# A change to a kernel

A Trainium2 kernel in raw Bass for eight cores. Each change is traced through the code before it is run; then its result is given, and at the end why.

## The inputs

From the reference program:

~~~python
kernel_name = 'mk_recurrent_d1_jaxref_1024_52b56f'
~~~

The reference program's inputs, by name, type and shape, before any split over the cores:

~~~text
L0_attn_x: float32 [8, 2048, 1024]
L0_attn_Wq: float32 [16, 1024, 64]
L0_attn_Wk: float32 [16, 1024, 64]
L0_attn_Wv: float32 [16, 1024, 64]
L0_attn_gn_weight: float32 [1024]
L0_attn_gn_bias: float32 [1024]
L0_attn_Wout: float32 [1024, 1024]
L0_ffn_router_weight: float32 [16, 1024]
L0_ffn_router_bias: float32 [16]
L0_ffn_w_gate: float32 [16, 512, 1024]
L0_ffn_w_up: float32 [16, 512, 1024]
L0_ffn_w_down: float32 [16, 1024, 512]
~~~

## The kernel

This version passes the check below. Parts that the changes do not touch are left out, as marked.

~~~python
import math
import contextlib
import numpy as np
import concourse.bass as bass
import concourse.mybir as mybir
import concourse.bass_utils as _bu
from concourse.bass_utils import run_bass_kernel_spmd
if not getattr(_bu, "_ldw_patched", False):
    _orig_run_command = _bu.run_command
    def _run_command_ldw(cmd, *a, **kw):
        try:
            cmd = ["--enable-ldw-opt=true" if c == "--enable-ldw-opt=false" else c
# ... lines 13 to 20 left out
U32 = mybir.dt.uint32
AF = mybir.ActivationFunctionType
ALU = mybir.AluOpType
AX = mybir.AxisListType
D = 1024
L = 2048
NH = 16
NP = 8
NT = 16
NE = 16
NK = 8
# ... lines 32 to 37 stand in the diff
C_ID, C_US, C_BLK = 0, 128, 256
C_KD = 384
C_THR = 392
# ... lines 41 to 50 stand in the diff
    x_d = nc.dram_tensor("x", [L, D], F32, kind="ExternalInput").ap()
    xT_d = nc.dram_tensor("xT", [D, L], F32, kind="ExternalInput").ap()
    wv_d = nc.dram_tensor("wv", [128, NK * D], F32, kind="ExternalInput").ap()
    wqk_d = nc.dram_tensor("wqk", [NP * 128, NK * 256], F32, kind="ExternalInput").ap()
    wout_d = nc.dram_tensor("wout", [128, NK * D], F32, kind="ExternalInput").ap()
    wrt_d = nc.dram_tensor("wrt", [128, 128], F32, kind="ExternalInput").ap()
# ... lines 57 to 59 left out
    wg_d = nc.dram_tensor("wg", [NE * 128, 4096], F32, kind="ExternalInput").ap()
    wu_d = nc.dram_tensor("wu", [NE * 128, 4096], F32, kind="ExternalInput").ap()
    wd_d = nc.dram_tensor("wd", [NE * 128, 4096], F32, kind="ExternalInput").ap()
# ... lines 63 to 69 stand in the diff
        PS = es.enter_context(nc.psum_tensor("parena", [128, 4096], F32))
        PSB = PS.bitcast(BF16)
        def sem(name):
            return es.enter_context(nc.semaphore(name))
        def af(off, w):
            return AR[:, off:off + w]
        def ab(off, w):
            return AR[:, off:off + w].bitcast(BF16)
        def bank(b, w=512, o=0):
            return PS[:, b * 512 + o:b * 512 + o + w]
        def bankb(b, w=1024, o=0):
            return PSB[:, b * 1024 + o:b * 1024 + o + w]
        XNT, VV, OT, ST, MISC = 0, 8192, 16384, 24576, 49152
# ... lines 83 to 86 left out
        xr = [af(OT + i * 1024, 1024) for i in range(8)]
        xn = [ab(ST + t * 512, 512) for t in range(NT)]
# ... lines 89 to 94 stand in the diff
        am = [[ab(46592 + i * 512 + h * 256, 256) for h in range(2)] for i in range(2)]
        sb = [ab(47616 + i * 256, 256) for i in range(2)]
        sp = [af(48128 + i * 256, 256) for i in range(2)]
        rawfm = AR[0:16, OT + 6144:OT + 8192]
        MK, G0, G1, RK = [af(OT + 5120 + i * 256, 256) for i in range(4)]
        INCL, X1, SLOT, QQ = [af(OT + 4096 + i * 256, 256) for i in range(4)]
        sg0 = [ST + 6144 * s for s in range(NS)]
# ... lines 102 to 114 stand in the diff
        xf = [af(32768 + i * 1024, 1024) for i in range(4)]
        sz = [af(36864 + i * 1024, 1024) for i in range(2)]
# ... lines 117 to 119 left out
        cst = af(o, NCST)
        o += NCST
        identb = ab(o, 64)
        ones = af(o + 64, 128)
        wrt = af(o + 192, 128)
# ... lines 125 to 127 left out
        MV = af(o, 32)
        STT = [af(o + 32 + i * 12, 12) for i in range(2)]
# ... lines 130 to 161 stand in the diff
        d_yg = [sem(f"d_yg{i}") for i in range(4)]
        d_xf = [sem(f"d_xf{i}") for i in range(4)]
        d_out = [sem(f"d_out{i}") for i in range(3)]
# ... lines 165 to 183 stand in the diff
        def _(sync):
            def load_mq(hp):
                sync.dma_start(out=mq[hp % 2], in_=mq_d[hp]).then_inc(d_mq[hp % 2], 16)
            def load_xt(k):
# ... lines 188 to 238 stand in the diff
            for t in range(NT):
                sync.wait_ge(v_f, t + 1)
                sync.dma_start(out=out_d[t * 128:(t + 1) * 128, :], in_=of[t % 3]).then_inc(d_out[t % 3], 16)
                if t + 4 < NT:
                    sync.dma_start(out=xf[t % 4], in_=x_d[(t + 4) * 128:(t + 5) * 128, :]).then_inc(d_xf[t % 4], 16)
            sync.wait_ge(d_out[0], 16 * 6)
            sync.wait_ge(d_out[1], 16 * 5)
# ... lines 246 to 296 stand in the diff
                    gpsimd.wait_ge(t_z, t - 3)
                for j in range(4):
                    gpsimd.indirect_dma_start(
                        out=yg[t % 4][j], out_offset=None, in_=y_d,
                        in_offset=bass.IndirectOffsetOnAxis(ap=SLI[:, t * 4 + j:t * 4 + j + 1], axis=0)
                    ).then_inc(d_yg[t % 4], 16)
        @block.tensor
        def _(tensor):
            def xn_transposes(t):
                tensor.wait_ge(v_xn, t + 1)
                if t >= 2:
                    tensor.wait_ge(a_xt, t - 1)
                for k in range(NK):
                    mm = tensor.transpose(bankb(t % 2, 128, k * 128), xn[t][:, k * 128:(k + 1) * 128], identb)
                mm.then_inc(t_T, 1)
# ... lines 312 to 322 stand in the diff
                tensor.wait_ge(d_xt[k % 2], 16 * (k // 2 + 1))
                for q in range(4):
# ... lines 325 to 340 stand in the diff
                hp, g = i // 4, i % 4
                if i == 0:
                    tensor.wait_ge(a_xt, NT)
                if g == 0:
                    tensor.wait_ge(d_wqk[hp], 16)
# ... lines 346 to 398 left out
            def incs(i):
# ... lines 400 to 403 left out
                for c in range(4):
                    for h in range(2):
                        mm = tensor.matmul(PS[h * 64:(h + 1) * 64, 2560 + c * 64:2560 + (c + 1) * 64],
                                           ktk[i % 2][:, c * 128 + h * 64:c * 128 + (h + 1) * 64],
                                           vt[g * 4 + c][:, hp * 128 + h * 64:hp * 128 + (h + 1) * 64],
                                           start=True, stop=True)
# ... lines 410 to 418 stand in the diff
                mm.then_inc(t_cs, 1)
            def prefix():
# ... lines 421 to 426 stand in the diff
                if i + 1 < NI:
                    q_project(i + 1)
                if i < NI:
                    k_turn(i)
                    scores(i)
                if i + 1 < NI:
# ... lines 433 to 452 stand in the diff
                s, r = i % NS, i // NS
                tensor.wait_ge(d_wu[s], 16 * (r + 1))
# ... lines 455 to 461 stand in the diff
                tensor.wait_ge(v_h, i + 1)
# ... lines 463 to 469 stand in the diff
                tensor.wait_ge(d_wd[s], 16 * (r + 1))
                tensor.wait_ge(v_ht, i + 1)
                if i >= 1:
                    tensor.wait_ge(a_ye, i)
                    tensor.wait_ge(v_ye, i)
                for q in range(4):
                    for h in range(2):
                        mm = tensor.matmul(bank(3 + h), ht[i % 2][:, q * 128:(q + 1) * 128],
                                           wd[s][:, q * 1024 + h * 512:q * 1024 + (h + 1) * 512],
                                           start=(q == 0), stop=(q == 3))
# ... lines 480 to 501 stand in the diff
                    down(i - 1)
# ... lines 503 to 541 left out
        def _(vector):
            cnt = {"own": 0}
            def own(ins):
                ins.then_inc(v_own, 1)
                cnt["own"] += 1
            def tt(out, a, b, op):
                own(vector.tensor_tensor(out, a, b, op=op))
            def ts(out, a, s1, op0, s2=None, op1=ALU.bypass):
                if s2 is None:
                    own(vector.tensor_scalar(out=out, in0=a, scalar1=s1, scalar2=None, op0=op0))
                else:
                    own(vector.tensor_scalar(out=out, in0=a, scalar1=s1, scalar2=s2, op0=op0, op1=op1))
            def done():
                vector.wait_ge(v_own, cnt["own"])
            def ce(a):
# ... lines 557 to 566 stand in the diff
                    vector.wait_ge(d_x[t % 8], 16 * (t // 8 + 1))
# ... lines 568 to 620 left out
            def rt_logits():
# ... lines 622 to 628 left out
                vector.tensor_tensor(ce(SIG), ce(G1), RST[:, :, None].broadcast_to([128, 16, 16]),
                                     op=ALU.mult).then_inc(v_lg, 1)
            def rt_groups():
# ... lines 632 to 645 stand in the diff
                done()
# ... lines 647 to 657 left out
                done()
# ... lines 659 to 685 stand in the diff
                done()
# ... lines 687 to 692 left out
                tt(ce(COMB), ce(G0), WS[:, :, None].broadcast_to([128, 16, 16]), ALU.mult)
# ... lines 694 to 700 stand in the diff
                   thr[:, None, :].broadcast_to([128, 16, 16]), ALU.is_gt)
# ... lines 702 to 713 left out
            def rt_pick(j, src, dst):
                g = G0 if j % 2 else G1
                own(vector.scalar_tensor_tensor(out=g, in0=QQ, scalar=float(j + 1), in1=src,
                                                op0=ALU.is_equal, op1=ALU.mult))
# ... lines 718 to 729 stand in the diff
                done()
# ... lines 731 to 738 left out
                vector.tensor_copy(IDX, EQ).then_inc(v_idx, 1)
            def routing(i):
                if i == 1:
                    rt_logits()
                if i == 2:
# ... lines 744 to 771 stand in the diff
                    states(i - 1)
# ... lines 773 to 782 left out
            def gn_finish():
# ... lines 784 to 796 left out
                vector.tensor_tensor(biasb, gnb, gbias, op=ALU.subtract).then_inc(v_gb, 1)
# ... lines 798 to 800 left out
                own(vector.memset(orow[0:1, :], 1.0))
# ... lines 802 to 815 stand in the diff
                    vector.wait_ge(t_y, i - 1)
                vector.tensor_copy(ht[i % 2], bankb(2, 512)).then_inc(v_ht, 1)
# ... lines 818 to 836 left out
            for t in range(NT):
# ... lines 838 to 841 left out
                vector.tensor_tensor(t1[t % 2], PS[:, (t % 2) * 1024:(t % 2 + 1) * 1024], sz[t % 2],
                                     op=ALU.mult).then_inc(v_t1, 1)
# ... lines 844 to 846 left out
                    vector.wait_ge(d_out[t % 3], 16 * (t // 3))
# ... lines 848 to 854 stand in the diff
                    scalar.activation(STD[:, t:t + 1], MV[:, 2 * t + 1:2 * t + 2], AF.Sqrt,
                                      bias=epsv[:, 0:1]).then_inc(a_sq, 1)
                if 1 <= t <= NT:
                    u = t - 1
                    scalar.wait_ge(t_T, u + 1)
                    scalar.copy(xnT_all[:, :, u * 128:(u + 1) * 128],
                                bankb(u % 2).rearrange("p (k l) -> p k l", l=128)).then_inc(a_xt, 1)
# ... lines 862 to 872 left out
            def kt_evict(i):
# ... lines 874 to 877 left out
                scalar.activation(ktk[i % 2], bankb(2, 512), AF.Copy, scale=kdec[:, hp:hp + 1]).then_inc(a_kt, 1)
            def sb_copy(i):
                scalar.wait_ge(v_sp, i + 1)
# ... lines 881 to 887 stand in the diff
                scalar.copy(s3[64:128, :, 64:128], p3[64:128]).then_inc(a_sb, 1)
            def o_evict(i):
                hp, g = i // 4, i % 4
                scalar.wait_ge(t_o, i + 1)
# ... lines 892 to 897 stand in the diff
            scalar.wait_ge(v_xn, NT)
            scalar.copy(rawfm, PS[0:16, 2048:4096]).then_inc(a_raw, 1)
            k_evict(0)
            for i in range(NI + 1):
# ... lines 902 to 908 left out
                if i + 1 < NI:
# ... lines 910 to 935 stand in the diff
                    scalar.wait_ge(v_t1, t - 1)
                scalar.activation(sz[t % 2], PS[:, 2048 + (t % 2) * 1024:2048 + (t % 2 + 1) * 1024],
                                  AF.Silu).then_inc(a_z, 1)
# ... lines 939 to 944 left out
def _host_constants():
    idx = np.arange(128)
    cst = np.zeros((128, NCST), np.float64)
# ... lines 948 to 950 left out
    for hp in range(NP):
        cst[:, C_KD + hp] = GAMMA[hp] ** (127.0 - idx)
    cst[:, C_THR:C_THR + 16] = 128.0 * np.arange(16)
# ... lines 954 to 962 stand in the diff
        mq[hp, :, 0:128] = np.where(idx[:, None] <= idx[None, :], (g ** -(idx + 1.0))[:, None], 0.0)
        mq[hp, :, 128:256] = (g ** (idx + 1.0) / 8.0)[None, :]
    return cst.astype(np.float32), mq.astype(np.float32)
def kernel(L0_attn_x, L0_attn_Wq, L0_attn_Wk, L0_attn_Wv, L0_attn_gn_weight,
           L0_attn_gn_bias, L0_attn_Wout, L0_ffn_router_weight, L0_ffn_router_bias,
           L0_ffn_w_gate, L0_ffn_w_up, L0_ffn_w_down):
    def f32(a):
        return np.ascontiguousarray(np.asarray(a), dtype=np.float32)
    x = f32(L0_attn_x)
    B = x.shape[0]
    wq, wk, wv = [f32(w).transpose(1, 0, 2).reshape(D, D) for w in (L0_attn_Wq, L0_attn_Wk, L0_attn_Wv)]
# ... lines 974 to 980 stand in the diff
        "rbias": f32(np.broadcast_to(f32(L0_ffn_router_bias).reshape(1, 16), (128, 16))),
# ... lines 982 to 998 left out
~~~

## The check

Each version is built for the chip and then run in the instruction-level simulator with its race detector on. The run must end, and the outputs must be finite and agree with the reference within bounds. A version can fail by a data race, a semaphore race, a deadlock, NaN or inf, wrong values, a read of memory that it has not written, or a refusal by the build. The simulator fills memory that was never written with NaN and refuses most reads of bytes that still belong to an earlier tile. The race detector takes semaphore waits and drains, with what follows from them, as order. Queue order serves between TensorE's matmuls and transposes, except in the row-tile case below; on another engine it does not order a compute instruction's write after an earlier compute instruction's read, whatever the distance. It also counts as data races, when nothing orders them, two engines on one PSUM bank and 32-partition quadrant, reads included; two matmuls from different row tiles of one tiling mode into one bank and quadrant; and two Pool instructions in which different Q7 cores both read or both write the same 16 partitions, the cores being counted from each operand's start partition. A wait on an engine's compute instruction covers its earlier compute instructions. Most reads of SBUF or PSUM bytes last written under another tensor's name are refused, padding included.

## Change 1, to the kernel above

~~~diff
--- before.py
+++ after.py
@@ -32,6 +32,8 @@
 NB = 79
 NS = 4
 PER = 20
+NX = 6
+NY = 5
 EPS = 1e-5
 GAMMA = [1.0 - 2.0 ** (-5 - math.floor(8 * (2 * hp) / NH)) for hp in range(NP)]
 G128 = [float(np.float32(g ** 128)) for g in GAMMA]
@@ -41,10 +43,9 @@
 C_BIO = 408
 C_PID = 488
 C_B4 = 490
-C_B16 = 494
 C_RC = 512
-C_RE = 768
-NCST = 1024
+C_IO = 768
+NCST = 896
 ARENA_W = 53120
 def build_program():
     nc = bass.Bass("TRN2", target_bir_lowering=False)
@@ -63,7 +64,7 @@
     cst_d = nc.dram_tensor("cst", [128, NCST], F32, kind="ExternalInput").ap()
     mq_d = nc.dram_tensor("mq", [NP, 128, 256], F32, kind="ExternalInput").ap()
     out_d = nc.dram_tensor("out", [L, D], F32, kind="ExternalOutput").ap()
-    xs_d = nc.dram_tensor("xs", [80 * 128, D], BF16, kind="Internal").ap()
+    xn_d = nc.dram_tensor("xnr", [L, D], BF16, kind="Internal").ap()
     y_d = nc.dram_tensor("y", [NB * 128, D], BF16, kind="Internal").ap()
     with contextlib.ExitStack() as es:
         AR = es.enter_context(nc.sbuf_tensor("arena", [128, ARENA_W], F32))
@@ -89,6 +90,11 @@
         wv = ab(32768, 4096)
         wqk = [ab(36864 + hp * 1024, 1024) for hp in range(NP)]
         xtr = [af(45056 + i * 2048, 2048) for i in range(2)]
+        oha = [ab(48640 + i * 256, 256) for i in range(2)]
+        ohb = [ab(OT + 6144 + i * 320, 320) for i in range(2)]
+        M8 = af(OT + 6784, 128)
+        BIG = af(OT + 4096, 1280)
+        EB, EQ = af(OT + 6912, 80), af(OT + 6992, 80)
         qd = [ab(45056 + i * 256, 256) for i in range(2)]
         kf = [ab(45568 + i * 256, 256) for i in range(2)]
         ktk = [ab(46080 + i * 256, 256) for i in range(2)]
@@ -102,13 +108,12 @@
         wg = [ab(o, 2048) for o in sg0]
         wu = [ab(o + 2048, 2048) for o in sg0]
         wd = [ab(o + 4096, 2048) for o in sg0]
-        xb = [ab(i * 512, 512) for i in range(4)]
-        sgf = [af(2048 + i * 512, 512) for i in range(2)]
-        hb = [ab(3072 + i * 256, 256) for i in range(2)]
-        ht = [ab(3584 + i * 256, 256) for i in range(2)]
-        yb = [ab(4096 + i * 512, 512) for i in range(4)]
-        brow = ab(6144, 512)
-        orow = ab(6656, 64)
+        xrow = [ab(i * 512, 512) for i in range(NX)]
+        xb = [ab(3072 + i * 512, 512) for i in range(2)]
+        sgf = af(4096, 512)
+        hb = ab(4608, 256)
+        ht = [ab(4864 + i * 256, 256) for i in range(2)]
+        yb = [ab(5376 + i * 512, 512) for i in range(NY)]
         wout = ab(VV, 4096)
         dg = [ab(VV + 4096 + i * 64, 64) for i in range(64)]
         yg = [[ab(ST + i * 2048 + j * 512, 512) for j in range(4)] for i in range(4)]
@@ -130,32 +135,35 @@
         STD, RST, epsv = af(o + 56, 16), af(o + 72, 16), af(o + 88, 1)
         o += 96
         SIG, SEL, SEL2, COMB = [af(o + i * 256, 256) for i in range(4)]
-        zer = ab(o + 256, 512)
+        brow = ab(o + 256, 512)
+        orow = ab(o + 768, 64)
         o += 1024
         T2, GR, GM, M9 = [af(o + i * 64, 64) for i in range(4)]
-        SL, WJ = af(o + 256, 64), af(o + 320, 64)
+        SL, WJ, LO, HI = [af(o + 256 + i * 64, 64) for i in range(4)]
+        o += 128
         SLI = af(o + 384, 64).bitcast(U32)
-        EB, EQ = af(o + 448, 80), af(o + 528, 80)
-        IDX = af(o + 608, 80).bitcast(U32)
-        WS, NM, BEND, BB = [af(o + 688 + i * 16, 16) for i in range(4)]
-        o += 752
+        IDX = af(o + 448, 80).bitcast(U32)
+        WS, NM, BEND, BB, NEED = [af(o + 528 + i * 16, 16) for i in range(5)]
+        o += 608
+        TOK = af(o, 80).bitcast(U32)
+        o += 80
         SUMS, SQS, ST16 = af(o, 32), af(o + 32, 32), af(o + 64, 16)
         gmean, gvar, gstd, grst, gscale, gbias = [af(o + 80 + i * 8, 8) for i in range(6)]
         biasb = ab(o + 128, 4)
         ident, ustr, blk = cst[:, 0:128], cst[:, 128:256], cst[:, 256:384]
         kdec = cst[:, C_KD:C_KD + 8]
         thr, bio, pid = cst[:, C_THR:C_THR + 16], cst[:, C_BIO:C_BIO + 80], cst[:, C_PID:C_PID + 1]
-        base4, base16 = cst[:, C_B4:C_B4 + 4], cst[:, C_B16:C_B16 + 16]
-        rst_c, rst_e = cst[:, C_RC:C_RC + 256], cst[:, C_RE:C_RE + 256]
+        base4 = cst[:, C_B4:C_B4 + 4]
+        rst, iot = cst[:, C_RC:C_RC + 256], cst[:, C_IO:C_IO + 128]
         mtok = MV[:, 0:32:2]
         d_cst = sem("d_cst")
         d_x = [sem(f"d_x{i}") for i in range(8)]
         d_xt = [sem(f"d_xt{i}") for i in range(2)]
         d_mq = [sem(f"d_mq{i}") for i in range(2)]
-        d_z, d_wv, d_sc, d_wo = sem("d_z"), sem("d_wv"), sem("d_sc"), sem("d_wo")
+        d_id, d_wv, d_xn, d_wo = sem("d_id"), sem("d_wv"), sem("d_xn"), sem("d_wo")
         d_wqk = [sem(f"d_wqk{i}") for i in range(NP)]
-        d_xb = [sem(f"d_xb{i}") for i in range(4)]
-        d_ys = [sem(f"d_ys{i}") for i in range(4)]
+        d_xr = [sem(f"d_xr{i}") for i in range(NX)]
+        d_ys = [sem(f"d_ys{i}") for i in range(NY)]
         d_wg = [sem(f"d_wg{i}") for i in range(NS)]
         d_wu = [sem(f"d_wu{i}") for i in range(NS)]
         d_wd = [sem(f"d_wd{i}") for i in range(NS)]
@@ -165,19 +173,21 @@
         t_T, t_V, t_R, t_rt, t_cs = sem("t_T"), sem("t_V"), sem("t_R"), sem("t_rt"), sem("t_cs")
         t_q, t_k, t_kt, t_sc, t_o, t_inc = (sem("t_q"), sem("t_k"), sem("t_kt"), sem("t_sc"), sem("t_o"),
                                             sem("t_inc"))
-        t_pf, t_gn, t_br = sem("t_pf"), sem("t_gn"), sem("t_br")
+        t_pf, t_tok, t_gn, t_br, t_xt = sem("t_pf"), sem("t_tok"), sem("t_gn"), sem("t_br"), sem("t_xt")
         t_g, t_u, t_ht, t_y, t_s, t_z = (sem("t_g"), sem("t_u"), sem("t_ht"), sem("t_y"), sem("t_s"),
                                          sem("t_z"))
         v_ini, v_st, v_rc, v_xn, v_q, v_m, v_sp = (sem("v_ini"), sem("v_st"), sem("v_rc"), sem("v_xn"),
                                                    sem("v_q"), sem("v_m"), sem("v_sp"))
         v_own, v_lg, v_sel, v_sl, v_idx, v_wj = (sem("v_own"), sem("v_lg"), sem("v_sel"), sem("v_sl"),
                                                  sem("v_idx"), sem("v_wj"))
+        v_eps, v_one, v_sbz = sem("v_eps"), sem("v_one"), sem("v_sbz")
+        v_oh, v_tok = sem("v_oh"), sem("v_tok")
         v_h, v_ht, v_ye, v_s16, v_gv, v_gb, v_wo, v_dg = (sem("v_h"), sem("v_ht"), sem("v_ye"), sem("v_s16"),
                                                           sem("v_gv"), sem("v_gb"), sem("v_wo"), sem("v_dg"))
         v_t1, v_f = sem("v_t1"), sem("v_f")
         a_sq, a_xt, a_v, a_raw, a_sig = sem("a_sq"), sem("a_xt"), sem("a_v"), sem("a_raw"), sem("a_sig")
         a_k, a_kt, a_sb, a_o, a_gs = sem("a_k"), sem("a_kt"), sem("a_sb"), sem("a_o"), sem("a_gs")
-        a_sg, a_ye, a_br, a_z = sem("a_sg"), sem("a_ye"), sem("a_br"), sem("a_z")
+        a_sg, a_ye, a_br, a_z, a_xb = sem("a_sg"), sem("a_ye"), sem("a_br"), sem("a_z"), sem("a_xb")
         block = es.enter_context(nc.Block())
         NI = 32
         @block.sync
@@ -188,51 +198,37 @@
                 if k >= 2:
                     sync.wait_ge(t_R, k - 1)
                 sync.dma_start(out=xtr[k % 2], in_=xT_d[k * 128:(k + 1) * 128, :]).then_inc(d_xt[k % 2], 16)
-            def zero_fill(i):
-                sync.dma_start(out=xs_d[i * 2048:(i + 1) * 2048, :].rearrange("(b p) c -> p b c", p=128),
-                               in_=zer[:, None, :].broadcast_to([128, 16, D])).then_inc(d_z, 16)
-            for t in range(2):
+            sync.dma_start(out=xr[0], in_=x_d[0:128, :]).then_inc(d_x[0], 16)
+            sync.dma_start(out=cst[:, 0:128], in_=cst_d[:, 0:128]).then_inc(d_id, 16)
+            for t in range(1, 4):
                 sync.dma_start(out=xr[t], in_=x_d[t * 128:(t + 1) * 128, :]).then_inc(d_x[t], 16)
-            sync.dma_start(out=cst, in_=cst_d).then_inc(d_cst, 16)
+            load_xt(0)
             sync.dma_start(out=wrt, in_=wrt_d).then_inc(d_cst, 16)
+            for t in range(4, 8):
+                sync.dma_start(out=xr[t], in_=x_d[t * 128:(t + 1) * 128, :]).then_inc(d_x[t], 16)
+            load_xt(1)
             sync.dma_start(out=rbias, in_=rbias_d).then_inc(d_cst, 16)
             sync.dma_start(out=gnw, in_=gnw_d).then_inc(d_cst, 16)
             sync.dma_start(out=gnb, in_=gnb_d).then_inc(d_cst, 16)
-            for t in range(2, 8):
-                sync.dma_start(out=xr[t], in_=x_d[t * 128:(t + 1) * 128, :]).then_inc(d_x[t], 16)
-            load_xt(0)
-            load_xt(1)
+            sync.dma_start(out=cst[:, 128:NCST], in_=cst_d[:, 128:NCST]).then_inc(d_cst, 16)
             load_mq(0)
             load_mq(1)
-            for t in range(8, NT):
-                sync.wait_ge(v_xn, t - 7)
-                sync.dma_start(out=xr[t - 8], in_=x_d[t * 128:(t + 1) * 128, :]).then_inc(d_x[t - 8], 16)
-            sync.wait_ge(v_ini, 4)
-            for k in range(2, NK):
-                load_xt(k)
-                if k < 7:
-                    zero_fill(k - 2)
+            for t in range(NT):
+                sync.wait_ge(v_xn, t + 1)
+                sync.dma_start(out=xn_d[t * 128:(t + 1) * 128, :], in_=xn[t]).then_inc(d_xn, 16)
+                if t + 8 < NT:
+                    sync.dma_start(out=xr[t], in_=x_d[(t + 8) * 128:(t + 9) * 128, :]).then_inc(d_x[t], 16)
+                if t >= 3 and t % 2 == 1 and t // 2 + 1 < NK:
+                    load_xt(t // 2 + 1)
             for hp in range(2, NP):
                 sync.wait_ge(v_m, 8 * (hp - 1))
                 load_mq(hp)
-            def load_xb(i):
-                r, s = i // NS, i % NS
-                b = PER * s + r
-                sync.dma_start_transpose(out=xb[i % 4].rearrange("p (k t) -> p k t", t=128),
-                                         in_=xs_d[b * 128:(b + 1) * 128, :]).then_inc(d_xb[i % 4], 16)
-            sync.wait_ge(d_sc, 64 * 16)
-            sync.wait_ge(t_k, NI)
-            for i in range(4):
-                load_xb(i)
             for i in range(NB):
-                if i >= 1 and i + 3 < NB:
-                    sync.wait_ge(t_u, i)
-                    load_xb(i + 3)
                 r, s = i // NS, i % NS
                 b = PER * s + r
                 sync.wait_ge(a_ye, i + 1)
                 sync.wait_ge(v_ye, i + 1)
-                sync.dma_start(out=y_d[b * 128:(b + 1) * 128, :], in_=yb[i % 4]).then_inc(d_ys[i % 4], 16)
+                sync.dma_start(out=y_d[b * 128:(b + 1) * 128, :], in_=yb[i % NY]).then_inc(d_ys[i % NY], 16)
             sync.wait_ge(t_y, NB)
             for t in range(4):
                 sync.dma_start(out=xf[t], in_=x_d[t * 128:(t + 1) * 128, :]).then_inc(d_xf[t], 16)
@@ -246,51 +242,70 @@
             sync.wait_ge(d_out[2], 16 * 5)
         @block.gpsimd
         def _(gpsimd):
-            for i in range(2):
-                gpsimd.dma_start(out=wv[:, i * 4096:(i + 1) * 4096],
-                                 in_=wv_d[:, i * 4096:(i + 1) * 4096]).then_inc(d_wv, 16)
+            gpsimd.dma_start(out=wv[:, 0:4096], in_=wv_d[:, 0:4096]).then_inc(d_wv, 16)
+            gpsimd.wait_ge(d_x[1], 16)
+            gpsimd.dma_start(out=wv[:, 4096:8192], in_=wv_d[:, 4096:8192]).then_inc(d_wv, 16)
             for hp in range(NP):
+                gpsimd.wait_ge(v_xn, min(2 * hp + 2, NT))
                 gpsimd.dma_start(out=wqk[hp], in_=wqk_d[hp * 128:(hp + 1) * 128, :]).then_inc(d_wqk[hp], 16)
-            gpsimd.wait_ge(v_xn, NT)
-            gpsimd.wait_ge(d_z, 80)
-            gpsimd.wait_ge(v_sl, 1)
-            for c in range(NT):
-                for j in range(4):
-                    gpsimd.indirect_dma_start(
-                        out=xs_d, out_offset=bass.IndirectOffsetOnAxis(ap=SLI[:, c * 4 + j:c * 4 + j + 1], axis=0),
-                        in_=xn[c], in_offset=None).then_inc(d_sc, 16)
             lim = gpsimd.to_reg(NE * 128 - 1)
             def gather(dst, src, col, done):
                 gpsimd.indirect_dma_start(
                     out=dst, out_offset=None, in_=src,
                     in_offset=bass.IndirectOffsetOnAxis(ap=IDX[:, col:col + 1], axis=0),
                     bounds_check=lim, oob_is_err=False).then_inc(done, 16)
-            gpsimd.wait_ge(v_idx, 1)
-            for i in range(NB):
+            def rows(i):
                 r, s = i // NS, i % NS
                 b = PER * s + r
-                if i == 0:
-                    gpsimd.wait_ge(d_sc, 64 * 16)
-                if i == 1:
-                    gpsimd.wait_ge(t_V, 2 * NT)
-                if i == 2:
-                    gpsimd.wait_ge(t_k, 24)
-                if i == 3:
-                    gpsimd.wait_ge(t_o, NI)
-                    gpsimd.wait_ge(a_sb, NI)
-                if i >= 4:
-                    gpsimd.wait_ge(t_g, i - 3)
+                gpsimd.indirect_dma_start(
+                    out=xrow[i % NX], out_offset=None, in_=xn_d,
+                    in_offset=bass.IndirectOffsetOnAxis(ap=TOK[:, b:b + 1], axis=0)).then_inc(d_xr[i % NX], 16)
+            gpsimd.wait_ge(v_idx, 1)
+            gpsimd.wait_ge(t_V, 2 * NT)
+            gpsimd.wait_ge(d_xn, 16 * NT)
+            gather(wg[0], wg_d, 0, d_wg[0])
+            gpsimd.wait_ge(d_wg[0], 16)
+            gather(wu[0], wu_d, 0, d_wu[0])
+            gpsimd.wait_ge(d_wu[0], 16)
+            gather(wd[0], wd_d, 0, d_wd[0])
+            gpsimd.wait_ge(d_wd[0], 16)
+            gather(wg[1], wg_d, PER, d_wg[1])
+            gpsimd.wait_ge(d_wg[1], 16)
+            gather(wu[1], wu_d, PER, d_wu[1])
+            gpsimd.wait_ge(d_wu[1], 16)
+            gather(wd[1], wd_d, PER, d_wd[1])
+            gpsimd.wait_ge(d_wd[1], 16)
+            gpsimd.wait_ge(t_k, 24)
+            gather(wg[2], wg_d, 2 * PER, d_wg[2])
+            gpsimd.wait_ge(d_wg[2], 16)
+            gather(wu[2], wu_d, 2 * PER, d_wu[2])
+            gpsimd.wait_ge(d_wu[2], 16)
+            gpsimd.wait_ge(v_tok, 1)
+            gpsimd.wait_ge(t_k, NI)
+            for i in range(NX):
+                rows(i)
+            gather(wd[2], wd_d, 2 * PER, d_wd[2])
+            gpsimd.wait_ge(t_o, NI)
+            gpsimd.wait_ge(a_sb, NI)
+            gather(wg[3], wg_d, 3 * PER, d_wg[3])
+            gather(wu[3], wu_d, 3 * PER, d_wu[3])
+            gather(wd[3], wd_d, 3 * PER, d_wd[3])
+            gpsimd.dma_start(out=wout, in_=wout_d).then_inc(d_wo, 16)
+            for i in range(4, NB):
+                r, s = i // NS, i % NS
+                b = PER * s + r
+                if i + 2 < NB:
+                    gpsimd.wait_ge(t_xt, i + 3 - NX)
+                    rows(i + 2)
+                gpsimd.wait_ge(t_g, i - 3)
                 gather(wg[s], wg_d, b, d_wg[s])
-                if i >= 4:
-                    gpsimd.wait_ge(t_u, i - 3)
+                gpsimd.wait_ge(t_u, i - 3)
                 gather(wu[s], wu_d, b, d_wu[s])
-                if i >= 4:
-                    gpsimd.wait_ge(t_y, i - 3)
+                gpsimd.wait_ge(t_y, i - 3)
                 gather(wd[s], wd_d, b, d_wd[s])
-                if i == 3:
-                    gpsimd.dma_start(out=wout, in_=wout_d).then_inc(d_wo, 16)
-            for q in range(4):
-                gpsimd.wait_ge(d_ys[q], 16 * ((NB - q + 3) // 4))
+            gpsimd.wait_ge(v_sl, 1)
+            for q in range(NY):
+                gpsimd.wait_ge(d_ys[q], 16 * ((NB - q + NY - 1) // NY))
             gpsimd.wait_ge(t_y, NB)
             for t in range(NT):
                 if t >= 4:
@@ -312,11 +327,13 @@
             def v_project(t):
                 tensor.wait_ge(a_xt, t + 1)
                 for h in range(2):
+                    if t == 0:
+                        tensor.wait_ge(d_wv, 16 * (h + 1))
                     if t >= 1:
                         tensor.wait_ge(a_v, 2 * (t - 1) + h + 1)
                     for k in range(NK):
                         mm = tensor.matmul(bank(2 + h), xnT[k][:, t * 128:(t + 1) * 128],
-                                           wv[:, k * 1024 + h * 512:k * 1024 + (h + 1) * 512],
+                                           wv[:, h * 4096 + k * 512:h * 4096 + (k + 1) * 512],
                                            start=(k == 0), stop=(k == NK - 1))
                     mm.then_inc(t_V, 1)
             def route(k):
@@ -325,16 +342,14 @@
                     mm = tensor.matmul(PS[0:16, (4 + q) * 512:(5 + q) * 512], wrt[:, k * 16:(k + 1) * 16],
                                        xtr[k % 2][:, q * 512:(q + 1) * 512], start=(k == 0), stop=(k == NK - 1))
                 mm.then_inc(t_R, 1)
-            tensor.wait_ge(v_ini, 4)
+            tensor.wait_ge(v_ini, 1)
             for t in range(NT + 1):
                 if t < NT:
                     xn_transposes(t)
-                if t == 1:
-                    tensor.wait_ge(d_wv, 32)
                 if t >= 1:
                     v_project(t - 1)
                 if t == 2:
-                    tensor.wait_ge(d_cst, 80)
+                    tensor.wait_ge(d_cst, 16)
                 if t >= 2 and t % 2 == 0:
                     route(t // 2 - 1)
             def q_project(i):
@@ -410,9 +425,11 @@
                 mm.then_inc(t_inc, 1)
             def raw_turn():
                 tensor.wait_ge(a_raw, 1)
+                tensor.wait_ge(d_cst, 80)
                 for c in range(NT):
                     mm = tensor.transpose(bank(7, 16, c * 16), rawfm[:, c * 128:(c + 1) * 128], ident[0:16, 0:16])
                 mm.then_inc(t_rt, 1)
+                tensor.wait_ge(v_one, 1)
                 for k in range(NK):
                     mm = tensor.matmul(bank(7, 16, 256), ones, wrt[:, k * 16:(k + 1) * 16],
                                        start=(k == 0), stop=(k == NK - 1))
@@ -421,6 +438,15 @@
                 tensor.wait_ge(v_sel, 1)
                 tensor.matmul(bank(7, 256), ustr, SEL2, start=True, stop=True)
                 tensor.matmul(bank(7, 256, 256), ones, SEL2, start=True, stop=True).then_inc(t_pf, 1)
+            def token_table(c):
+                tensor.wait_ge(v_oh, c + 1)
+                if c == 0:
+                    tensor.wait_ge(v_sl, 1)
+                for j in range(4):
+                    mm = tensor.matmul(bank(7, 160), oha[c % 2][:, j * 128:(j + 1) * 128],
+                                       ohb[c % 2][:, j * 160:(j + 1) * 160],
+                                       start=(c == 0 and j == 0), stop=(c == NT - 1 and j == 3))
+                mm.then_inc(t_tok, 1)
             q_project(0)
             k_project(0)
             for i in range(NI + 1):
@@ -433,20 +459,30 @@
                     k_project(i + 1)
                 if i == 0:
                     raw_turn()
-                if i == 13:
+                if i == 7:
                     prefix()
+                if 13 <= i < 21:
+                    token_table(2 * i - 26)
+                    token_table(2 * i - 25)
                 if i >= 1:
                     outs(i - 1)
                 if i < NI:
                     incs(i)
+            def x_turn(i):
+                tensor.wait_ge(d_xr[i % NX], 16 * (i // NX + 1))
+                if i >= 1:
+                    tensor.wait_ge(a_xb, i)
+                for k in range(NK):
+                    mm = tensor.transpose(bankb(5, 128, k * 128), xrow[i % NX][:, k * 128:(k + 1) * 128], identb)
+                mm.then_inc(t_xt, 1)
             def gate(i):
                 s, r = i % NS, i // NS
-                tensor.wait_ge(d_xb[i % 4], 16 * (i // 4 + 1))
+                tensor.wait_ge(a_xb, i + 1)
                 tensor.wait_ge(d_wg[s], 16 * (r + 1))
                 if i >= 1:
                     tensor.wait_ge(a_sg, i)
                 for k in range(NK):
-                    mm = tensor.matmul(bank(0), xb[i % 4][:, k * 128:(k + 1) * 128],
+                    mm = tensor.matmul(bank(0), xb[i % 2][:, k * 128:(k + 1) * 128],
                                        wg[s][:, k * 512:(k + 1) * 512], start=(k == 0), stop=(k == NK - 1))
                 mm.then_inc(t_g, 1)
             def up(i):
@@ -455,7 +491,7 @@
                 if i >= 1:
                     tensor.wait_ge(v_h, i)
                 for k in range(NK):
-                    mm = tensor.matmul(bank(1), xb[i % 4][:, k * 128:(k + 1) * 128],
+                    mm = tensor.matmul(bank(1), xb[i % 2][:, k * 128:(k + 1) * 128],
                                        wu[s][:, k * 512:(k + 1) * 512], start=(k == 0), stop=(k == NK - 1))
                 mm.then_inc(t_u, 1)
             def h_turn(i):
@@ -463,7 +499,7 @@
                 if i >= 1:
                     tensor.wait_ge(v_ht, i)
                 for q in range(4):
-                    mm = tensor.transpose(bankb(2, 128, q * 128), hb[i % 2][:, q * 128:(q + 1) * 128], identb)
+                    mm = tensor.transpose(bankb(2, 128, q * 128), hb[:, q * 128:(q + 1) * 128], identb)
                 mm.then_inc(t_ht, 1)
             def down(i):
                 s, r = i % NS, i // NS
@@ -480,22 +516,26 @@
                 mm.then_inc(t_y, 1)
             def gn_sums():
                 tensor.wait_ge(v_s16, 1)
+                tensor.wait_ge(v_tok, 1)
                 tensor.matmul(bank(7, 16), blk, ST16, start=True, stop=True).then_inc(t_gn, 1)
             def bias_row():
                 tensor.wait_ge(d_wo, 16)
                 tensor.wait_ge(v_gb, 1)
                 for h in range(2):
                     for k in range(NK):
-                        mm = tensor.matmul(PS[0:1, (5 + h) * 512:(6 + h) * 512], biasb[:, k:k + 1],
+                        mm = tensor.matmul(PS[0:1, (6 + h) * 512:(7 + h) * 512], biasb[:, k:k + 1],
                                            wout[:, k * 1024 + h * 512:k * 1024 + (h + 1) * 512],
                                            start=(k == 0), stop=(k == NK - 1))
                 mm.then_inc(t_br, 1)
             tensor.wait_ge(a_kt, NI)
             tensor.wait_ge(v_m, 2 * NI)
+            x_turn(0)
             for i in range(NB + 1):
                 if i < NB:
                     gate(i)
                     up(i)
+                if i + 1 < NB:
+                    x_turn(i + 1)
                 if i == 1:
                     gn_sums()
                 if i >= 1:
@@ -557,10 +597,9 @@
                 return a.rearrange("p (c e) -> p c e", e=16)
             def g4(a):
                 return a.rearrange("p (c e) -> p c e", e=4)
-            vector.memset(zer.bitcast(F32), 0.0).then_inc(v_ini, 1)
-            vector.memset(epsv, EPS).then_inc(v_ini, 1)
-            vector.memset(ones, 1.0).then_inc(v_ini, 1)
-            vector.wait_ge(d_cst, 80)
+            vector.memset(epsv, EPS).then_inc(v_eps, 1)
+            vector.memset(ones, 1.0).then_inc(v_one, 1)
+            vector.wait_ge(d_id, 16)
             vector.tensor_copy(identb, ident).then_inc(v_ini, 1)
             for t in range(NT + 1):
                 if t < NT:
@@ -632,14 +671,20 @@
                 vector.wait_ge(a_sig, 1)
                 tt(ce(MK), ce(SIG), rbias[:, None, :].broadcast_to([128, 16, 16]), ALU.add)
                 done()
-                m4 = g4(MK)
-                for n, (a, b) in enumerate([(0, 1), (0, 2), (0, 3), (1, 2), (1, 3), (2, 3)]):
-                    dst = T2 if n == 0 else GM
-                    tt(dst, m4[:, :, a], m4[:, :, b], ALU.add)
-                    done()
-                    if n > 0:
-                        tt(T2, T2, GM, ALU.max)
-                        done()
+                pair = MK.rearrange("p (n two) -> p n two", two=2)
+                tt(G0[:, 0:128], pair[:, :, 0], pair[:, :, 1], ALU.max)
+                tt(G0[:, 128:256], pair[:, :, 0], pair[:, :, 1], ALU.min)
+                done()
+                hi = G0[:, 0:128].rearrange("p (n two) -> p n two", two=2)
+                lo = G0[:, 128:256].rearrange("p (n two) -> p n two", two=2)
+                tt(T2, hi[:, :, 0], hi[:, :, 1], ALU.max)
+                tt(GM, hi[:, :, 0], hi[:, :, 1], ALU.min)
+                tt(M9, lo[:, :, 0], lo[:, :, 1], ALU.max)
+                done()
+                tt(GM, GM, M9, ALU.max)
+                done()
+                tt(T2, T2, GM, ALU.add)
+                done()
             def rt_group_rank():
                 t4, gr = g4(T2), g4(GR)
                 own(vector.tensor_copy(gr, base4[:, None, :].broadcast_to([128, 16, 4])))
@@ -659,27 +704,31 @@
                 tt(g4(MK), g4(MK), GM[:, :, None].broadcast_to([128, 64, 4]), ALU.mult)
                 done()
                 tt(g4(MK), g4(MK), M9[:, :, None].broadcast_to([128, 64, 4]), ALU.add)
-                own(vector.tensor_copy(ce(RK), base16[:, None, :].broadcast_to([128, 16, 16])))
-                done()
-            def rt_rank(lo, hi):
-                mk, rk = ce(MK), ce(RK)
-                for d in range(lo, hi):
-                    g = ce(G0 if d % 2 else G1)[:, :, 0:16 - d]
-                    tt(g, mk[:, :, 0:16 - d], mk[:, :, d:16], ALU.is_ge)
-                    done()
-                    tt(rk[:, :, d:16], rk[:, :, d:16], g, ALU.add)
-                    done()
-                    tt(rk[:, :, 0:16 - d], rk[:, :, 0:16 - d], g, ALU.subtract)
-                    done()
+                done()
+            def rt_top(lo, hi):
+                for c in range(lo, hi):
+                    own(vector.max(M8[:, c * 8:(c + 1) * 8], MK[:, c * 16:(c + 1) * 16]))
             def rt_select():
-                vector.wait_ge(d_z, 80)
-                ts(SEL, RK, 3.5, ALU.is_lt)
-                vector.tensor_scalar(out=SEL2.rearrange("p (e c) -> p c e", c=16), in0=ce(RK), scalar1=3.5,
-                                     scalar2=None, op0=ALU.is_lt).then_inc(v_sel, 1)
-                done()
-                vector.wait_ge(v_sel, 1)
+                fourth = M8[:, 3:128:8]
+                done()
+                tt(ce(G0), ce(MK), fourth[:, :, None].broadcast_to([128, 16, 16]), ALU.is_gt)
+                tt(ce(G1), ce(MK), fourth[:, :, None].broadcast_to([128, 16, 16]), ALU.is_equal)
+                done()
+                own(vector.reduce_sum(NEED, ce(G0), axis=AX.X))
+                own(vector.tensor_tensor_scan(RK, rst, G1, 0.0, op0=ALU.mult, op1=ALU.add))
+                done()
+                ts(NEED, NEED, -1.0, ALU.mult, 4.5, ALU.add)
+                done()
+                tt(ce(RK), ce(RK), NEED[:, :, None].broadcast_to([128, 16, 16]), ALU.is_lt)
+                done()
+                tt(G1, G1, RK, ALU.mult)
+                done()
+                tt(SEL, G0, G1, ALU.add)
+                done()
+                vector.tensor_copy(SEL2.rearrange("p (e c) -> p c e", c=16), ce(SEL)).then_inc(v_sel, 1)
+            def rt_weights():
                 tt(G0, SIG, SEL, ALU.mult)
-                own(vector.tensor_tensor_scan(RK, rst_e, SEL, 0.0, op0=ALU.mult, op1=ALU.add))
+                own(vector.tensor_tensor_scan(RK, rst, SEL, 0.0, op0=ALU.mult, op1=ALU.add))
                 done()
                 own(vector.reduce_sum(WS, ce(G0), axis=AX.X))
                 tt(QQ, RK, SEL, ALU.mult)
@@ -694,7 +743,7 @@
                 done()
             def rt_slots():
                 vector.wait_ge(t_pf, 1)
-                own(vector.tensor_tensor_scan(INCL, rst_c, bank(7, 256, 256), 0.0, op0=ALU.mult, op1=ALU.add))
+                own(vector.tensor_tensor_scan(INCL, rst, bank(7, 256, 256), 0.0, op0=ALU.mult, op1=ALU.add))
                 done()
                 tt(X1, INCL, bank(7, 256, 256), ALU.subtract)
                 tt(ce(G0), INCL.rearrange("p (e c) -> p e c", c=16)[:, :, 15:16].broadcast_to([128, 16, 16]),
@@ -718,12 +767,45 @@
                 done()
                 own(vector.reduce_sum(dst[:, j:64:4], ce(g), axis=AX.X))
                 done()
+            def rt_split():
+                vector.tensor_copy(SLI, SL).then_inc(v_sl, 1)
+                vector.wait_ge(v_sl, 1)
+                own(vector.tensor_scalar(out=LO.bitcast(U32), in0=SLI, scalar1=127, scalar2=None, op0=ALU.bitwise_and))
+                done()
+                own(vector.tensor_copy(HI, LO.bitcast(U32)))
+                done()
+                own(vector.tensor_copy(LO, HI))
+                tt(GR, SL, HI, ALU.subtract)
+                done()
+                ts(HI, GR, 0.0078125, ALU.mult)
+                done()
+            def one_hot(c):
+                if c >= 2:
+                    vector.wait_ge(t_tok, c - 1)
+                a, b = oha[c % 2].rearrange("p (j n) -> p j n", n=128), ohb[c % 2].rearrange("p (j n) -> p j n", n=160)
+                tt(b[:, :, 0:80], bio[:, None, :].broadcast_to([128, 4, 80]),
+                   HI[:, c * 4:c * 4 + 4, None].broadcast_to([128, 4, 80]), ALU.is_equal)
+                tt(a, iot[:, None, :].broadcast_to([128, 4, 128]),
+                   LO[:, c * 4:c * 4 + 4, None].broadcast_to([128, 4, 128]), ALU.is_equal)
+                done()
+                ts(b[:, :, 80:160], b[:, :, 0:80], float(c), ALU.mult)
+                done()
+                vector.tensor_scalar(out=b[:, :, 0:80], in0=b[:, :, 0:80], scalar1=pid, scalar2=None,
+                                     op0=ALU.mult).then_inc(v_oh, 1)
+            def rt_tokens():
+                vector.wait_ge(t_tok, NT)
+                own(vector.tensor_copy(EQ, bank(7, 80)))
+                done()
+                own(vector.scalar_tensor_tensor(out=EB, in0=bank(7, 80, 80), scalar=128.0, in1=EQ,
+                                                op0=ALU.mult, op1=ALU.add))
+                done()
+                vector.tensor_copy(TOK, EB).then_inc(v_tok, 1)
             def rt_blocks():
-                own(vector.memset(EB, 0.0))
-                for e in range(16):
-                    done()
-                    own(vector.scalar_tensor_tensor(out=EB, in0=bio, scalar=BEND[:, e:e + 1], in1=EB,
-                                                    op0=ALU.is_ge, op1=ALU.add))
+                big = BIG.rearrange("p (b e) -> p b e", e=16)
+                tt(big, bio[:, :, None].broadcast_to([128, 80, 16]), BEND[:, None, :].broadcast_to([128, 80, 16]),
+                   ALU.is_ge)
+                done()
+                own(vector.reduce_sum(EB, big, axis=AX.X))
                 done()
                 ts(EB, EB, 15.0, ALU.min)
                 own(vector.memset(EQ, 0.0))
@@ -744,28 +826,33 @@
                     rt_groups()
                 if i == 3:
                     rt_group_rank()
-                if 4 <= i < 12:
-                    rt_rank(2 * i - 7, min(2 * i - 5, 16))
-                if i == 12:
+                if i == 4:
+                    rt_top(0, 12)
+                if i == 5:
+                    rt_top(12, 16)
                     rt_select()
-                if i == 14:
+                if i == 6:
+                    rt_weights()
+                if i == 8:
                     rt_slots()
-                    rt_pick(0, SLOT, SL)
-                    rt_pick(1, SLOT, SL)
-                if i == 15:
-                    rt_pick(2, SLOT, SL)
-                    rt_pick(3, SLOT, SL)
-                    vector.tensor_copy(SLI, SL).then_inc(v_sl, 1)
-                    rt_pick(0, COMB, WJ)
-                    rt_pick(1, COMB, WJ)
-                    rt_pick(2, COMB, WJ)
-                    rt_pick(3, COMB, WJ)
+                if i == 9:
+                    for j in range(4):
+                        rt_pick(j, SLOT, SL)
+                    rt_split()
+                if i == 10:
+                    for j in range(4):
+                        rt_pick(j, COMB, WJ)
                     vector.memset(ST16, 0.0).then_inc(v_wj, 1)
-                if i == 16:
+                if i == 11:
                     rt_blocks()
+                if 12 <= i < 20:
+                    one_hot(2 * i - 24)
+                    one_hot(2 * i - 23)
+                if i == 21:
+                    rt_tokens()
             vector.wait_ge(t_R, NK)
             for b in range(2):
-                vector.memset(sb[b].bitcast(F32), 0.0).then_inc(v_ini, 1)
+                vector.memset(sb[b].bitcast(F32), 0.0).then_inc(v_sbz, 1)
             q_scale(0)
             for i in range(NI + 1):
                 if i >= 1:
@@ -802,14 +889,14 @@
             def h_mult(i):
                 vector.wait_ge(t_u, i + 1)
                 vector.wait_ge(a_sg, i + 1)
-                if i >= 2:
-                    vector.wait_ge(t_ht, i - 1)
-                vector.tensor_tensor(hb[i % 2], sgf[i % 2], bank(1), op=ALU.mult).then_inc(v_h, 1)
+                if i >= 1:
+                    vector.wait_ge(t_ht, i)
+                vector.tensor_tensor(hb, sgf, bank(1), op=ALU.mult).then_inc(v_h, 1)
             def y_evict(i):
                 vector.wait_ge(t_y, i + 1)
-                if i >= 4:
-                    vector.wait_ge(d_ys[i % 4], 16 * (i // 4))
-                vector.tensor_copy(yb[i % 4][:, 512:1024], bank(4)).then_inc(v_ye, 1)
+                if i >= NY:
+                    vector.wait_ge(d_ys[i % NY], 16 * (i // NY))
+                vector.tensor_copy(yb[i % NY][:, 512:1024], bank(4)).then_inc(v_ye, 1)
             def ht_evict(i):
                 vector.wait_ge(t_ht, i + 1)
                 if i >= 2:
@@ -848,7 +935,7 @@
                 vector.tensor_tensor(of[t % 3], t1[t % 2], xf[t % 4], op=ALU.add).then_inc(v_f, 1)
         @block.scalar
         def _(scalar):
-            scalar.wait_ge(v_ini, 4)
+            scalar.wait_ge(v_eps, 1)
             for t in range(NT + 2):
                 if t < NT:
                     scalar.wait_ge(v_st, t + 1)
@@ -881,7 +968,7 @@
                 if i >= 2:
                     scalar.wait_ge(t_o, i - 1)
                 if i == 0:
-                    scalar.wait_ge(v_ini, 6)
+                    scalar.wait_ge(v_sbz, 2)
                 s3 = sb[i % 2].rearrange("p (c a) -> p c a", a=128)
                 p3 = sp[i % 2].rearrange("p (c a) -> p c a", a=64)
                 scalar.copy(s3[0:64, :, 0:64], p3[0:64])
@@ -892,6 +979,8 @@
                 if i == 16:
                     scalar.wait_ge(v_idx, 1)
                     scalar.wait_ge(v_wj, 1)
+                if i == 24:
+                    scalar.wait_ge(v_tok, 1)
                 scalar.activation(oT[hp][:, g * 512:(g + 1) * 512], bank(6), AF.Copy, accum_out=SUMS[:, i:i + 1])
                 scalar.activation(bank(6), bank(6), AF.Square, accum_out=SQS[:, i:i + 1]).then_inc(a_o, 1)
             scalar.wait_ge(t_R, NK)
@@ -910,26 +999,34 @@
                     k_evict(i + 1)
                 if i >= 1:
                     o_evict(i - 1)
+            def xb_evict(i):
+                scalar.wait_ge(t_xt, i + 1)
+                if i >= 2:
+                    scalar.wait_ge(t_u, i - 1)
+                scalar.copy(xb[i % 2], bankb(5)).then_inc(a_xb, 1)
+            xb_evict(0)
             for i in range(NB + 1):
                 if i == 3:
                     scalar.wait_ge(v_gv, 1)
                     scalar.activation(gstd, gvar, AF.Sqrt, bias=epsv[:, 0:1]).then_inc(a_gs, 1)
                 if i < NB:
                     scalar.wait_ge(t_g, i + 1)
-                    if i >= 2:
-                        scalar.wait_ge(v_h, i - 1)
-                    scalar.activation(sgf[i % 2], bank(0), AF.Silu).then_inc(a_sg, 1)
+                    if i >= 1:
+                        scalar.wait_ge(v_h, i)
+                    scalar.activation(sgf, bank(0), AF.Silu).then_inc(a_sg, 1)
+                if i + 1 < NB:
+                    xb_evict(i + 1)
                 if i >= 1:
                     u = i - 1
                     scalar.wait_ge(t_y, u + 1)
-                    if u >= 4:
-                        scalar.wait_ge(d_ys[u % 4], 16 * (u // 4))
-                    scalar.copy(yb[u % 4][:, 0:512], bank(3)).then_inc(a_ye, 1)
+                    if u >= NY:
+                        scalar.wait_ge(d_ys[u % NY], 16 * (u // NY))
+                    scalar.copy(yb[u % NY][:, 0:512], bank(3)).then_inc(a_ye, 1)
                 if i == 21:
                     scalar.wait_ge(t_br, 1)
                     for h in range(2):
                         scalar.copy(brow[0:1, h * 512:(h + 1) * 512],
-                                    PS[0:1, (5 + h) * 512:(6 + h) * 512]).then_inc(a_br, 1)
+                                    PS[0:1, (6 + h) * 512:(7 + h) * 512]).then_inc(a_br, 1)
             for t in range(NT):
                 scalar.wait_ge(t_z, t + 1)
                 if t >= 2:
@@ -954,9 +1051,8 @@
     cst[:, C_BIO:C_BIO + 80] = np.arange(80)
     cst[:, C_PID] = idx
     cst[:, C_B4:C_B4 + 4] = 3 - np.arange(4)
-    cst[:, C_B16:C_B16 + 16] = 15 - np.arange(16)
     cst[:, C_RC:C_RC + 256] = np.tile((np.arange(16) > 0), 16)
-    cst[:, C_RE:C_RE + 256] = np.tile((np.arange(16) > 0), 16)
+    cst[:, C_IO:C_IO + 128] = np.arange(128)
     mq = np.zeros((NP, 128, 256), np.float64)
     for hp in range(NP):
         g = GAMMA[hp]
@@ -974,7 +1070,7 @@
     qk = np.stack([wq.reshape(NK, 128, NP, 128), wk.reshape(NK, 128, NP, 128)], axis=3)
     cst, mq = _host_constants()
     shared = {
-        "wv": f32(wv.reshape(NK, 128, D).transpose(1, 0, 2).reshape(128, NK * D)),
+        "wv": f32(wv.reshape(NK, 128, 2, 512).transpose(1, 2, 0, 3).reshape(128, NK * D)),
         "wqk": f32(qk.transpose(2, 1, 0, 3, 4).reshape(NP * 128, NK * 256)),
         "wout": f32(f32(L0_attn_Wout).reshape(NK, 128, D).transpose(1, 0, 2).reshape(128, NK * D)),
         "wrt": f32(f32(L0_ffn_router_weight).T.reshape(NK, 128, NE).transpose(1, 0, 2).reshape(128, 128)),
~~~

### Trace

1. The diff in order.
 - Constants: NX=6, NY=5, NCST 896, `C_IO`; C_B16 and C_RE go.
 - DRAM: `xs_d` becomes `xn_d` [L, D].
 - SBUF: new `oha`, `ohb`, `M8`, `BIG`, moved `EB`/`EQ`; FFN buffers `xrow`, `xb`, `sgf`, `hb`, `ht`, `yb` re-laid; `LO`, `HI`, `NEED`, `TOK` added; `brow`/`orow` moved.
 - Semaphores: `d_id`, `d_xn`, `d_xr[6]`, `d_ys[5]`, `t_tok`, `t_xt`, `v_eps`, `v_one`, `v_sbz`, `v_oh`, `v_tok`, `a_xb`.
 - sync: loads reordered, `cst` split in two, xn stores added, zero fill and transposing loads removed.
 - gpsimd: `wv` halves, weight gathers, row gathers.
 - tensor: waits split, `token_table` in bank 7, `x_turn` in bank 5, bias row in banks 6 and 7.
 - vector: routing rewritten. scalar: `v_ini` wait becomes `v_eps`; `xb_evict` added.
 - Host: `wv` packed by halves.

2. FFN layout. `xrow` takes words 0 to 3072, `xb` to 4096, `sgf` to 4608, `hb` to 4864, `ht` to 5376, `yb` to 7936, inside the 8192 words of XNT. Could a row gather overwrite xnT still in use? `gpsimd.wait_ge(t_k, NI)` precedes `rows(i)`; k_project(31) follows q_project(31) on TensorE, whose matmuls complete in order. Closed.

3. Routing scratch. `ohb` spans OT+6144 to 6784, `M8` to 6912, `EB`/`EQ` to 7072, all in the hp=6 output slice. `if i == 24: scalar.wait_ge(v_tok, 1)` holds o_evict(24) until the last use. `BIG`, OT+4096 to 5376, is done before `v_idx`, awaited at i=16. `oha`, 48640 to 49152, shares words with xtr[1] and wd[3]: vector first waits `t_R` NK, and wd[3] is gathered after `t_o` NI, past token_table(15) at i=20.

4. Gathers. wg[0] to wd[0] cover 24576 to 30720, where xn lives; `t_V` 32 and `d_xn` 256 cover both readers. wg[2] and wu[2] cover wqk 0 to 3 and follow `t_k` 24. Row reuse: rows(6) at i=4 needs x_turn(0), and waits `t_xt` 1; rows(78) needs x_turn(72), and at i=76 waits 73. Store counts: q=0 gives 83//5=16 for blocks 0 to 75; q=4 gives 79//5=15.

5. Bank 5. Does x_turn(0) meet a vector read of the last increments? outs(31) follows incs(31). The body of outs is left out, but sb_copy(31) sits behind `v_sp` 32 and outs reads `sb`. No failure shown. Bank 7: `token_table(0)` waits `v_sl`, issued after rt_slots has read the prefix sums, and gn_sums waits `v_tok`.

6. FFN pipeline for a cycle. x_turn(0), xb_evict(0), gate(0), up(0), x_turn(1). The scalar runs Silu(0), then xb_evict(1) on `t_xt` 2; gate(1) waits `a_xb` 2 and `a_sg` 1. At i=40, xb_evict(40) waits `t_u` 39, so up(38) has left xb[0]. No cycle.

7. The `d_wv` waits. Two DMAs increment one semaphore: half 0, then after `gpsimd.wait_ge(d_x[1], 16)` half 1. No wait on `d_wv` stands between them; `d_x[1]` concerns another transfer. v_project(0) waits `16 * (h + 1)`, thus 16 for h=0. Can 16 be reached without half 0 complete? The Trainium skill's DMA page says each transfer's 16 counts come from engines finishing independently, that two DMAs in flight on one semaphore can fill each other's count, and that completion is not FIFO per issuer. So 16 can mix increments of both halves. The formerly printed wait, 32, was the total and had no such ambiguity. This is a semaphore race.

8. The `d_cst` waits. Increments come from `wrt`, `rbias`, `gnw`, `gnb` and `cst[:, 128:NCST]`: five DMAs, 80 in all. The sync queue issues all five with no wait between them: `wrt` after load_xt(0), the others after load_xt(1), before the first `v_xn` wait. `if t == 2: tensor.wait_ge(d_cst, 16)` is meant for `wrt` alone. Any of five transfers can supply the 16, so route(0) may read `wrt` unlanded. `raw_turn` uses 80, the total, and is sound. The same fault as step 7, a second time.

9. Waits that went with the removed `vector.wait_ge(d_cst, 80)`. Vector now waits `d_id` 16 before `identb`, and scalar waits `v_eps` 1 in place of `v_ini` 4. `kt_evict` reads `scale=kdec[:, hp:hp + 1]`, cst column 384, written by the last cst DMA. Does TensorE carry the order? `raw_turn` waits `d_cst` 80, but comes after k_turn(0) and k_project(1) at i=0, so k_turn(0) does not carry that wait. Lines 874 to 877 are left out. No printed wait on the total of `d_cst` stands before kt_evict(0): a probable data race behind the earlier one. Reads of `rbias`, `thr` and `bio` follow `t_rt`, after the 80.

10. Remaining arithmetic. The host packing `reshape(NK, 128, 2, 512).transpose(1, 2, 0, 3)` agrees with `h * 4096 + k * 512`. The top-two sum takes max(max hi + ...) as the larger of both highs plus the larger of min(highs) and max(lows), which is right. Token tables use bf16 values up to 127 and 15, exact. Nothing fails here.

11. Weighing. The partial waits on `d_wv` at 16 and `d_cst` at 16 are met in the first trips of the projection loop, and different outstanding increments can satisfy each on the printed lines. The `kdec` read comes later and leans on left-out lines. The forecast is a semaphore race, with a data race as the next likeliest.

Verdict before the run: it fails with a semaphore race (chance of passing: 10 in 100).

### Result

The version failed with a semaphore race.

~~~text
SemaphoreRace: PE (I-1319) waits for semaphore $114 d_wv >= 16, which can be met by Pool (I-419) (incremented it to 16) and also by Pool (I-421) (incremented it to 32): on hardware the wait may pass after either.
~~~

## Trying a fix

Step 7 found the reported fault: PE's `d_wv` >= 16 is met by either Pool load of a `wv` half, reaching 16 or 32. Steps 8 and 9 name the same slip on `d_cst` and the likely unordered `kdec` read. Each partial wait needs one possible source; separate `d_wv` semaphores keep the halves free to overlap.

~~~diff
--- before.py
+++ after.py
@@ -161,5 +161,6 @@
         d_xt = [sem(f"d_xt{i}") for i in range(2)]
         d_mq = [sem(f"d_mq{i}") for i in range(2)]
-        d_id, d_wv, d_xn, d_wo = sem("d_id"), sem("d_wv"), sem("d_xn"), sem("d_wo")
+        d_id, d_xn, d_wo = sem("d_id"), sem("d_xn"), sem("d_wo")
+        d_wv = [sem(f"d_wv{i}") for i in range(2)]
         d_wqk = [sem(f"d_wqk{i}") for i in range(NP)]
         d_xr = [sem(f"d_xr{i}") for i in range(NX)]
@@ -208,4 +209,5 @@
                 sync.dma_start(out=xr[t], in_=x_d[t * 128:(t + 1) * 128, :]).then_inc(d_x[t], 16)
             load_xt(1)
+            sync.wait_ge(d_cst, 16)
             sync.dma_start(out=rbias, in_=rbias_d).then_inc(d_cst, 16)
             sync.dma_start(out=gnw, in_=gnw_d).then_inc(d_cst, 16)
@@ -243,7 +245,7 @@
         @block.gpsimd
         def _(gpsimd):
-            gpsimd.dma_start(out=wv[:, 0:4096], in_=wv_d[:, 0:4096]).then_inc(d_wv, 16)
+            gpsimd.dma_start(out=wv[:, 0:4096], in_=wv_d[:, 0:4096]).then_inc(d_wv[0], 16)
             gpsimd.wait_ge(d_x[1], 16)
-            gpsimd.dma_start(out=wv[:, 4096:8192], in_=wv_d[:, 4096:8192]).then_inc(d_wv, 16)
+            gpsimd.dma_start(out=wv[:, 4096:8192], in_=wv_d[:, 4096:8192]).then_inc(d_wv[1], 16)
             for hp in range(NP):
                 gpsimd.wait_ge(v_xn, min(2 * hp + 2, NT))
@@ -329,5 +331,5 @@
                 for h in range(2):
                     if t == 0:
-                        tensor.wait_ge(d_wv, 16 * (h + 1))
+                        tensor.wait_ge(d_wv[h], 16)
                     if t >= 1:
                         tensor.wait_ge(a_v, 2 * (t - 1) + h + 1)
@@ -986,4 +988,5 @@
             scalar.wait_ge(t_R, NK)
             scalar.wait_ge(v_xn, NT)
+            scalar.wait_ge(d_cst, 80)
             scalar.copy(rawfm, PS[0:16, 2048:4096]).then_inc(a_raw, 1)
             k_evict(0)
~~~

Each `d_wv` semaphore now has one transfer. The four later `d_cst` increments follow the sync wait for `wrt`, so 16 has one meaning and the total stays 80. ScalarE waits for that total before any `kdec` read. The added waits depend only on transfers already issued or needing no ScalarE progress, so no cycle appears. One more semaphore is used. The main risk is another fault in the rewritten routing or in left-out lines; passing is somewhat likelier than not. Chance of passing: 64 in 100.

The patched version passed the check.

The pass confirms that the separate `d_wv` semaphores and the ordered `d_cst` loads satisfy the check; the patched version was not run on a chip. They cure both partial waits. `sync.wait_ge(d_cst, 16)` gives up overlap of `wrt` with the later loads, which its own semaphore would keep. `scalar.wait_ge(d_cst, 80)` rests on left-out lines, may be more order than needed, and no hunk was tested alone.

## Why change 1 failed

Where several DMAs each add 16 to one semaphore, as here on `d_wv` and `d_cst`, an increment that a wait for at least a count did not count is safe only when it is ordered after the wait, or after the increments that the wait counted. The Trainium skill's DMA page gives the harm on a chip: TensorE may read bytes of half 0 that have not landed (not run). Before the change the waits were for the totals, `d_wv` 32 and `d_cst` 80, which only all the loads together can reach.

The trace in hindsight. The forecast was right, for the real cause: step 7 decided it. Step 8's fault is real in the code, although the run stopped before naming it; the patched version removes it by ordering the four later loads after the first. Step 9's "probable data race" is not borne out by any run: the failing run reported none, and the patched version adds a ScalarE wait for all of `d_cst`, so its pass cannot tell whether left-out lines already ordered the `kdec` read. Step 5 also leaned on the unprinted body of `outs`. The pass bears out the closings of steps 2 to 6 in the simulator.

To carry over. When a change splits a load or turns a wait for a semaphore's total into a wait for part of it, check whether another DMA in flight increments the same semaphore with nothing ordering it after that wait or after the increments that the wait counts.
